# A change to a kernel

A Trainium2 kernel in raw Bass. Each change is traced through the code before it is run; then its result is given, and at the end why.

## The inputs

The reference program's inputs, by name, type and shape:

~~~text
L0_attn_x: float32 [1, 4096, 256]
L0_attn_w_in_local: float32 [768, 256]
L0_attn_b_in_local: float32 [768]
L0_attn_w_out_local: float32 [256, 256]
L0_attn_b_out_local: float32 [256]
L0_attn_w_in_global: float32 [768, 256]
L0_attn_b_in_global: float32 [768]
L0_attn_w_out_global: float32 [256, 256]
L0_attn_b_out_global: float32 [256]
L0_ffn_gate_weight: float32 [32, 256]
L0_ffn_e_score_correction_bias: float32 [32]
L0_ffn_experts_gate_up: float32 [32, 256, 256]
L0_ffn_experts_down: float32 [32, 256, 128]
L0_ffn_shared_gate_w: float32 [256, 256]
L0_ffn_shared_up_w: float32 [256, 256]
L0_ffn_shared_down_w: float32 [256, 256]
~~~

## The kernel

This version passes the check below. Parts that the changes do not touch are left out, as marked.

~~~python
from contextlib import ExitStack
import numpy as np
import concourse.bass as bass
from concourse import mybir
F32 = mybir.dt.float32
I32 = mybir.dt.int32
U32 = mybir.dt.uint32
ALU = mybir.AluOpType
ACT = mybir.ActivationFunctionType
X_AXIS = mybir.AxisListType.X
P = 128
D = 256
KC = D // P
T = 4096
NT = T // P
E = 32
I = 128
# ... lines 18 to 24 left out
SEG = 64
NSEG = T // SEG
HL, HDL = 8, 32
HG, HDG = 4, 64
# ... lines 29 to 31 left out
CAP = P + T
# ... lines 33 to 60 left out
class Steps:
    def __init__(self, eng, sem):
        self.eng, self.sem, self.base, self.n = eng, sem, 0, 0
    def rebase(self, base):
        self.base, self.n = base, 0
    def did(self, ins):
        ins.then_inc(self.sem, 1)
        self.n += 1
    def sync(self):
        self.eng.wait_ge(self.sem, self.base + self.n)
    def then(self, ins):
        self.did(ins)
        self.sync()
def build(nc, x_in, gate_t, gate_bias, wgu_in, wdn_in, wsg_in, wsu_in, wsd_in,
          wi_l, bi_l, wo_l, bo_l, wi_g, bi_g, wo_g, bo_g, out):
    ctx = ExitStack()
    with ctx:
        def sb(name, shape, dt=F32):
            return ctx.enter_context(nc.sbuf_tensor(name, shape, dt))
        def sem(name):
            return ctx.enter_context(nc.semaphore(name))
# ... lines 82 to 90 left out
        wol = sb("wol", [P, KC, D])
        wig = sb("wig", [P, KC, 3 * D])
        wog = sb("wog", [P, KC, D])
        bil = sb("bil", [P, 3 * KC])
        big = sb("big", [P, 3 * KC])
        bout = sb("bout", [P, 2, D])
        gbias = sb("gbias", [P, E])
        ident = sb("ident", [P, P])
        ones = sb("ones", [P, P])
        before = sb("before", [P, P])
        share_of = sb("share_of", [P, 2])
        share_rstd = sb("share_rstd", [P, NT, 2])
        minus_mean = sb("minus_mean", [P, NT, 2])
# ... lines 104 to 153 left out
        red = sb("red", [P, D])
        two_sums = [yb[:, 2 * j:2 * j + 2, :] for j in range(2)]
        third_sum = [red[:], sg[:].rearrange("p j i -> p (j i)")]
# ... lines 157 to 166 left out
        def share(*shape):
            n = int(np.prod(shape))
            v = flat[:, at[0]:at[0] + n]
            at[0] += n
# ... lines 171 to 178 stand in the diff
        ot = share(D)
        xn2t = [xbt[:], share(2, D)]
        def rows_t(n):
            return xn2t[n // 2 % 2][:, n % 2, :]
# ... lines 183 to 185 left out
        seg_v = flat[:, own_at + P:own_at + 3 * P]
        seg_ot = flat[:, own_at + 3 * P:own_at + 4 * P]
        seg_qk = yb[:, 0, :].rearrange("p (m s) -> p m s", m=4)
        seg_sub = yb[:, 1:3, :].rearrange("p a (h s) -> p (a h) s", h=HG)
        seg_pt = yb[:, 3, :].rearrange("p (h s) -> p h s", h=HG)
        seg_max = sb("seg_max", [NSEG, HG])
        seg_den = sb("seg_den", [NSEG, HG])
        seg_rden = sb("seg_rden", [NSEG, HG])
# ... lines 194 to 196 left out
        psum_ = sb("psum_", [P, HL])
        prob = sb("prob", [P, HL, SEG])
# ... lines 199 to 204 stand in the diff
        ps = ctx.enter_context(nc.psum_tensor("ps", [P, 8, 512], F32))
        ld_x = [sem(f"ld_x{k}") for k in range(3)]
# ... lines 207 to 259 left out
        class CombineSems:
            def __init__(self, n):
# ... lines 262 to 268 left out
                self.red = s("cb_red")
                self.part = s("cb_part")
                self.sum = s("cb_sum")
                self.out = s("cb_out")
        class SumSems:
            def __init__(self):
                s = lambda name: sem(f"{name}_0")
                self.ans = [[s(f"cs_ans{part}_{j}") for j in range(3)] for part in range(2)]
                self.four = s("cs_four")
                self.pair = s("cs_pair")
                self.own = s("cs_own")
                self.sum = s("cs_sum")
        R = [RouteSems(n) for n in range(2)]
        X = [ExpertSems(n) for n in range(2)]
        C0, C1 = SumSems(), CombineSems(1)
        m_w = sem("mean_weights")
        row_b = sem("row_biases")
        row_v = sem("row_vector")
        row_p = sem("row_tensor")
# ... lines 288 to 293 stand in the diff
        a_xts = sem("at_xts")
        a_qk = sem("at_qk")
        a_qks = sem("at_qks")
# ... lines 297 to 300 left out
        a_ex = sem("at_ex")
        a_pr = sem("at_prob")
        a_pt = sem("at_pt")
# ... lines 304 to 307 left out
        a_out = sem("at_out")
        a_x2 = sem("at_x2")
# ... lines 310 to 346 left out
        def sp_route(sp, s, more=None):
# ... lines 348 to 360 left out
        def sp_experts(sp, r, s):
# ... lines 362 to 366 left out
            def body(g, peeled):
                for q in range(4):
                    n = g * 4 + q
                    first = sp.value_load(itab[0:1, bass.ds(n + 2 * P, 1)], min_val=0, max_val=E * CAP - P)
                    if not peeled:
                        sp.wait_ge(s.tx, n - 3)
                        sp.wait_ge(s.pick, n * 2 - 6)
                    sp.dma_start(blk[:, q, :], rows_dram[bass.ds(first, P), :]).then_inc(s.ld[q], 16)
# ... lines 375 to 497 left out
        def pool_sum(pool, s):
            for i in range(NT):
                two = sums_of[i % 3][1]
                pool.wait_ge(s.ans[1][i % 3], 16 * (i // 3 + 1))
                pool.tensor_tensor(two[:, 0:D], two[:, 0:D], two[:, D:], ALU.add).then_inc(s.pair, 1)
        def pool_combine(pool, s):
            def body(i, j):
                for k, sums in enumerate((two_sums[j][:, 0, :], two_sums[j][:, 1, :], third_sum[j])):
                    pool.wait_ge(s.red, i * 2 + (1 if k < 2 else 2))
                    if k:
                        pool.wait_ge(s.part, i * 3 + k)
                    pool.sem_inc(ppassed, 1)
                    pool.tensor_tensor(xtile(i), xtile(i), sums, ALU.add).then_inc(s.part, 1)
            by_pairs(pool, NT, body)
        QK, HD, VO, RT = 4, 5, 6, 7
        T2, OUT = 0, HD
        V0 = D
        RK_ATTEND = 1
        AFTER_S = P
        LG0, RK0 = 2 * P, 2 * P + 2 * E
        def mm(out_, lhs, rhs, start=True, stop=True):
            return nc.tensor.matmul(out_, lhs, rhs, start=start, stop=stop)
# ... lines 520 to 533 left out
        def pe_route_rk(pe, s, p, bank):
# ... lines 535 to 538 left out
            mm(rk(2, 1), ones[:], sel[:, 1, :], start=False).then_inc(s.rk, 1)
# ... lines 540 to 566 left out
            def body(p, k):
                transposed(p + 1, 1 - k)
                positive(pe, s.rkr, p)
                pe_route_rk(pe, s, p, VO)
                for t in range(2):
                    pe_shared_dn(pe, s, p * 2 + t, t)
                gate_up(p + 1)
# ... lines 574 to 585 left out
        def pe_experts(pe, s):
# ... lines 587 to 594 left out
            def tx(n, q):
                pe.wait_ge(s.ld[q], 16 * (n // 4 + 1) if isinstance(n, int) else n * 4 + (16 - 4 * q))
# ... lines 597 to 599 left out
            def step(n, q, m=None):
# ... lines 601 to 613 left out
                if m is None or n >= 2:
# ... lines 615 to 617 left out
                    mm(ps[:, DN + j, 0:D], hbt[:, j, :], wdn[:, bass.ds(e2 * D, D)]).then_inc(s.d, 1)
                if m is None or 1 <= n < NB + 1:
                    pe.wait_ge(s.h, n)
                    pe.transpose(ps[:, HT + 1 - j, 0:P], hb[:, 1 - j, :], ident[:]).then_inc(s.ht, 1)
# ... lines 622 to 635 left out
        def pe_combine(pe, s):
            def gate_up(i, q):
                pe.wait_ge(s.xs[q], 16 * (i // 4 + 1) if isinstance(i, int) else i * 4 + (16 - 4 * q))
# ... lines 639 to 660 left out
        def pe_sum(pe, s):
            def body(i, q):
                j = i % 3
                four = sums_of[j][0]
                pe.wait_ge(s.ans[0][j], 16 * (i // 3 + 1))
                positive(pe, s.sum, i - 3)
                for k in range(4):
                    m = mm(ps[:, q, 0:D], ident[:], four[:, k * D:(k + 1) * D], start=(k == 0), stop=(k == 3))
                m.then_inc(s.four, 1)
            def mean(i):
                pe.wait_ge(m_w, i // 4 + 1)
                for c in range(KC):
                    m = mm(ps[:, MEANS, c * NSEG + 2 * i:c * NSEG + 2 * i + 2], xres[:, i, c * P:(c + 1) * P],
                           share_rstd[:, i, :])
                return m
            for i in range(NT):
# ... lines 677 to 748 stand in the diff
            for m_ in range(2):
                q = 2 * half + m_
                for c in range(KC):
                    m = mm(ps[:, bank, m_ * 2 * P:(m_ + 1) * 2 * P].rearrange("p (t q) -> p t q", t=2),
                           wil[:, c, q * P:(q + 1) * P], xn2t[k][:, :, c * P:(c + 1) * P],
                           start=(c == 0), stop=(c == KC - 1))
            m.then_inc(a_qk, 1)
        def pe_v(pe, i, n):
            positive(pe, a_vs, i)
            for g in range(2):
                for c in range(KC):
                    for half in range(2):
                        m = mm(ps[half * SEG:(half + 1) * SEG, VO, V0 + g * P:V0 + (g + 1) * P],
                               rows_t(n)[:, c * P + g * SEG:c * P + (g + 1) * SEG],
# ... lines 763 to 786 stand in the diff
            pe.sem_inc(a_passed, 1)
            for g in range(2):
                for r in range(4):
                    for half, bank in enumerate((HD, VO)):
                        keys, at_ = slice(half * SEG, (half + 1) * SEG), g * P + r * HDL
                        m = mm(ps[HDL * r:HDL * (r + 1), bank, g * SEG:(g + 1) * SEG],
                               vv[keys, j, at_:at_ + HDL], pt[keys, g * 4 + r, :])
            m.then_inc(a_o, 1)
        def pe_attend(pe, i, j, k, between):
            def turn(place):
# ... lines 797 to 803 stand in the diff
                        a, b = HDL * r, SEG * g
                        keys = slice(j * P + b, j * P + b + SEG)
                        m = mm(ps[b:b + SEG, r, c * SEG:(c + 1) * SEG], qt[k][a:a + HDL, c, keys],
                               kt[a:a + HDL, c, keys])
            m.then_inc(a_s, 1)
            turn("after scores")
            if exists(i - 1):
                pe_mix(pe, i - 1, 1 - j)
            if exists(i + 2 - j):
                pe_qk(pe, i + 4 - j, j, i, 1 - k)
            turn("after qk")
            if exists(i - 1):
                pe_out(pe, i - 1)
            turn("after out")
            if exists(i + 1):
                pe_v(pe, i + 1, 2 * k + j + 1)
            turn("after v")
            if exists(i + 4):
                pe_t2(pe, i + 4)
            turn("before prob")
            pe.wait_ge(a_pr, i + 1)
            if exists(i + 2 - j):
                pe.wait_ge(a_qks, i + 3)
            pe.sem_inc(a_passed, 1)
            for r in range(4):
                for g in range(2):
                    seg = slice(g * SEG, (g + 1) * SEG)
                    m = pe.transpose(ps[:, QK + g, r * SEG:(r + 1) * SEG],
# ... lines 832 to 838 stand in the diff
                        pe.wait_ge(s.ex, p - 1)
                    pe_route_t(pe, s, p * 2 - 2, 2 * (1 - k))
                def ranks():
                    if pair_exists(p - 2):
                        pe.wait_ge(a_ex, min(p * 2 + 2, NT) if isinstance(p, int) else p * 2 + 2)
                        pe_route_rk(pe, s, p - 2, RK_ATTEND)
                def second():
                    pe_route_lg(pe, s, p * 2 - 2, 2 * (1 - k))
                    pe_route_t(pe, s, p * 2 - 1, 2 * (1 - k) + 1)
                def before_prob():
                    ranks()
                    if pair_exists(p - 1):
                        second()
                odd = {}
                odd["before prob"] = before_prob
                if pair_exists(p - 1):
                    odd["after v"] = first
                    odd["last"] = lambda: pe_route_lg(pe, s, p * 2 - 1, 2 * (1 - k) + 1)
# ... lines 857 to 863 stand in the diff
                        pe_mix(pe, NT - 1, 1)
                        pe_out(pe, NT - 1)
                    ranks()
                    if pair_exists(p - 1):
# ... lines 868 to 878 stand in the diff
            act.wait_ge(s.xt, i + 1)
            if s is R[0]:
# ... lines 881 to 883 left out
            act.copy(xnt[:, j, :], ps[:, RT, 0:D]).then_inc(s.xts, 1)
# ... lines 885 to 889 left out
        def act_route_rows(act, s, p, k):
# ... lines 891 to 893 left out
            act.copy(rows[:, 2 * k:2 * k + 2, 0:D], xn[:, 2 * k:2 * k + 2, :]).then_inc(s.rx, 1)
# ... lines 895 to 905 left out
            def body(p, k):
                shared(p)
                transposed(p + 1, 1 - k)
                act_route_rows(act, s, p, k)
            transposed(0, 0)
            pairs_by_two(act, body, NT // 2)
        def act_experts(act, s):
            def xt_copy(n, j):
                act.wait_ge(s.tx, n + 1)
                positive(act, s.gu, n - 1)
                act.copy(xbt[:, j, :], ps[:, TX + j, 0:D]).then_inc(s.xt, 1)
            def step(n, j, m=None):
# ... lines 918 to 921 left out
                if m is None or n >= 1:
                    act.wait_ge(s.ht, n)
                    positive(act, s.d, n - 2)
                    act.copy(hbt[:, 1 - j, :], ps[:, HT + 1 - j, 0:P]).then_inc(s.hts, 1)
# ... lines 926 to 939 left out
            def body(i, j):
                act.wait_ge(s.gu, i + 1)
                positive(act, s.h, i - 1)
                act.activation(ssg[:, j, :], ps[:, j, 0:SI], ACT.Silu).then_inc(s.sg, 1)
            by_pairs(act, NT, body)
# ... lines 945 to 955 stand in the diff
            act.wait_ge(a_v, i + 1)
            positive(act, a_o, i - 1)
            act.copy(vv[:, j, :], ps[:, VO, V0:V0 + D]).then_inc(a_vs, 1)
        def act_qk(act, p, half, k, bank=QK):
            act.wait_ge(a_qk, p * 2 + 1 + half)
            positive(act, a_s, p * 2 - 2 + 2 * half)
            dst = kt if half else qt[k]
            for m_ in range(2):
                b = 2 * half + m_
                a = act.activation(dst[:, m_, :], ps[:, bank, m_ * 2 * P:(m_ + 1) * 2 * P], ACT.Identity,
                                   bias=bil[:, b:b + 1])
            a.then_inc(a_qks, 1)
        def act_heads(act, i):
            act.wait_ge(a_o, i + 1)
            positive(act, a_out, i)
            act.copy(ot.rearrange("p (c q) -> p c q", c=KC), ps[:, HD:VO + 1, 0:P]).then_inc(a_ots, 1)
# ... lines 972 to 981 stand in the diff
            act.copy(pt.rearrange("p (g r) q -> p g (r q)", g=2), ps[:, QK:QK + 2, 0:4 * SEG]).then_inc(a_pts, 1)
        def act_attend(act, i, p, j, k, between):
            def turn(place):
                if place in between:
                    between[place]()
            if exists(i - 1):
                act_prob(act, i - 1)
            turn("first")
# ... lines 990 to 992 left out
            for h in range(HL):
                r, c = h % 4, h // 4
                at_ = 2 * r + c
                a = act.activation(ssub[:, at_, :], ps[:, r, c * SEG:(c + 1) * SEG], ACT.Exp,
                                   bias=nmax[:, h:h + 1], scale=float(HDL) ** -0.5,
                                   accum_out=psum_[:, at_:at_ + 1])
            a.then_inc(a_ex, 1)
            turn("after exp")
# ... lines 1001 to 1004 left out
            turn("after v")
            if exists(i + 4):
                act_xt(act, i + 4, 2 * k + j)
            turn("last")
# ... lines 1009 to 1016 stand in the diff
                    odd["after v"] = lambda: act_route_xt(act, s, p * 2 - 2, 2 * (1 - k))
                def last():
                    if pair_exists(p - 1):
                        act_route_xt(act, s, p * 2 - 1, 2 * (1 - k) + 1)
                    if pair_exists(p - 2):
                        act_route_rows(act, s, p - 2, k)
                odd["last"] = last
                if pair_exists(p):
                    act_attend(act, p * 2, p, 0, k, even)
                    act_attend(act, p * 2 + 1, p, 1, k, odd)
                else:
                    act_route_ex(act, s, p - 2)
                    if p == NT // 2:
                        act_prob(act, NT - 1)
                        act_heads(act, NT - 1)
# ... lines 1032 to 1045 stand in the diff
            st.then(v.tensor_scalar(a, var, EPS, None, ALU.add))
            st.then(v.tensor_scalar(b.bitcast(I32), a.bitcast(I32), 1, None, ALU.arith_shift_right))
            st.then(v.tensor_scalar(y.bitcast(I32), b.bitcast(I32), -1.0, float(MAGIC), ALU.mult, ALU.add))
# ... lines 1049 to 1051 left out
        def newton(st, y, a, b, steps):
            v = nc.vector
            for _ in range(steps):
                st.then(v.tensor_tensor(b, y, y, ALU.mult))
                st.then(v.scalar_tensor_tensor(out=b, in0=b, scalar=-0.5, in1=a, op0=ALU.mult, op1=ALU.mult))
                st.then(v.scalar_tensor_tensor(out=y, in0=b, scalar=1.5, in1=y, op0=ALU.add, op1=ALU.mult))
        def xtile(i):
            return xres[:, bass.ds(i, 1), :].rearrange("p a d -> p (a d)")
        def mean_of(i):
            return mv[:, bass.ds(i, 1), 0:1].rearrange("p a b -> p (a b)")
        def v_statistics(v, st, i, n, steps=3):
            st.sync()
            v.sem_inc(vpassed, 1)
            for t in range(n):
                st.did(v.bn_stats(stats4[:, t, :], xtile(i + t)))
# ... lines 1067 to 1114 left out
        def v_route_ranks(v, st, s, p, bank):
# ... lines 1116 to 1118 left out
            v.tensor_tensor(base[:], ps[:, bank, RK0 + 2 * E:RK0 + 3 * E], base[:], ALU.add).then_inc(s.rkr, 1)
# ... lines 1120 to 1145 left out
        def v_pairs(v, st, body, last, steps, rest=2):
# ... lines 1147 to 1159 left out
        def v_route(v, st, s):
            st.then(v.tensor_copy(base[:], iota_cap[:]))
            def statistics(p):
                if pair_exists(p):
                    v_statistics(v, st, p * 2, 4)
# ... lines 1165 to 1170 left out
            def add_shared(p):
                for t in range(2):
                    v.wait_ge(s.sh_d, p * 2 + t + 1)
                    v.scalar_tensor_tensor(out=xtile(p * 2 + t), in0=ps[:, SHARED_DN + t, 0:D], scalar=HALF,
                                           in1=xtile(p * 2 + t), op0=ALU.mult, op1=ALU.add).then_inc(s.sh_x, 1)
            def body(p, k):
                if pair_exists(p + 1):
                    v_norm(v, s, p + 1, 1 - k, 2 - 2 * k)
                v_route_groups(v, st, s, p)
                v_route_six(v, st, s, p)
                hidden(p)
                v_route_ranks(v, st, s, p, VO)
                v_route_weights(v, st, s, p, k)
                v_route_slots(v, st, s, p, k)
                add_shared(p)
                if isinstance(p, int) and p < 2:
                    v.wait_ge(ld_x[p + 1], 16)
                if k == 0:
                    statistics(p + 2)
# ... lines 1190 to 1231 left out
        def v_experts(v, st, s):
            start = st.base + st.n
            st.rebase(start)
            def pick(n, q):
                v.wait_ge(s.ld[q], 16 * (n // 4 + 1) if isinstance(n, int) else n * 4 + (16 - 4 * q))
# ... lines 1237 to 1274 left out
        def v_sum(v, st, s):
            def own(i):
                v.wait_ge(s.pair, i + 1)
                v.tensor_tensor(xtile(i), sums_of[i % 3][1][:, 0:D], xtile(i), ALU.add).then_inc(s.own, 1)
            def stats_of(i):
                v.wait_ge(s.sum, i + 1)
# ... lines 1281 to 1287 left out
            def roots(g, turn):
                a, b = newt[:, 0, 0:4], newt[:, 1, 0:4]
                if turn == 0:
                    st.sync()
                    st.did(v.tensor_copy(mv[:, bass.ds(g * 4, 4), :], mv4[:]))
                    seed(st, mv4[:, :, 1], rstd4[:], a, b)
                else:
                    newton(st, rstd4[:], a, b, 1)
                    if turn == 3:
                        four = slice(g * 4, g * 4 + 4)
                        st.did(v.tensor_copy(rstd[:, four], rstd4[:]))
                        st.then(v.tensor_tensor(share_rstd[:, four, :],
                                                share_of[:].unsqueeze(1).to_broadcast([P, 4, 2]),
                                                rstd4[:].unsqueeze(2).to_broadcast([P, 4, 2]), ALU.mult))
                        v.scalar_tensor_tensor(out=minus_mean[:, four, :], in0=share_rstd[:, four, :], scalar=-1.0,
                                               in1=mv[:, four, 0:1].to_broadcast([P, 4, 2]),
                                               op0=ALU.mult, op1=ALU.mult).then_inc(m_w, 1)
            def final(i, q):
                v.wait_ge(s.own, i + 1)
                v.wait_ge(s.four, i + 1)
                v.tensor_tensor(xtile(i), ps[:, q, 0:D], xtile(i), ALU.add).then_inc(s.sum, 1)
            def body(g, q):
                i = g * 4 + q
                done, turn = (g - 1, q - 1) if q else (g - 2, 3)
                if exists(i):
# ... lines 1313 to 1333 stand in the diff
            for k, b in enumerate((bil, big)):
                for c in range(KC):
                    v.tensor_copy(bvb[:, k * KC + c, :],
                                  b[:, 2 * KC + c:2 * KC + c + 1].to_broadcast([P, NSEG])).then_inc(row_b, 1)
# ... lines 1338 to 1349 stand in the diff
                positive(v, s.d, i - 1)
                v.tensor_tensor(hsh[:, j, :], ssg[:, j, :], ps[:, j, SI:2 * SI], ALU.mult).then_inc(s.h, 1)
            def final(i, q):
                v.wait_ge(s.part, i * 3 + 3)
                v.wait_ge(s.d, i + 1)
                v.scalar_tensor_tensor(out=xtile(i), in0=ps[:, 2 + q, 0:D], scalar=HALF, in1=xtile(i),
                                       op0=ALU.mult, op1=ALU.add).then_inc(s.sum, 1)
            def body(i, q):
                j = q % 2
                if exists(i + 1):
                    hidden(i + 1, 1 - j)
                v.wait_ge(s.ans[0][j], 16 + visits(i, j, 2, 16))
                positive(v, s.part, i * 3 - 4)
                a = ans[:, j, :].rearrange("p (k d) -> p k d", k=TOPK)
                v.tensor_tensor(two_sums[j], a[:, 0:2, :], a[:, 2:4, :], ALU.add).then_inc(s.red, 1)
                v.wait_ge(s.ans[1][j], 16 + visits(i, j, 2, 16))
                positive(v, s.part, i * 3 - 3)
                v.tensor_tensor(third_sum[j], a[:, 4, :], a[:, 5, :], ALU.add).then_inc(s.red, 1)
                if exists(i - 1):
                    final(i - 1, (q + 3) % 4)
# ... lines 1370 to 1375 left out
            for q in range(4):
                body(NT - 4 + q, q)
# ... lines 1378 to 1416 stand in the diff
                            ALU.subtract, ALU.mult).then_inc(a_xn, 1)
        def v_out(v, i):
            v.wait_ge(a_out, i + 1)
            v.tensor_tensor(xtile(i), ps[:, OUT, D:2 * D], xtile(i), ALU.add).then_inc(a_x2, 1)
        def v_attend(v, st, i, between):
            def turn(place):
                if place in between:
                    between[place]()
            v.wait_ge(a_s, i + 1)
            sview = ps[:, 0:4, 0:2 * SEG].rearrange("p r (c k) -> p r c k", c=2)
            mview = smax[:].rearrange("p (c r) -> p r c", c=2)
            st.then(v.tensor_reduce(mview, sview, X_AXIS, ALU.max))
            v.tensor_scalar(nmax[:], smax[:], -float(HDL) ** -0.5, None, ALU.mult).then_inc(a_max, 1)
# ... lines 1430 to 1435 stand in the diff
            v.tensor_tensor(prob[:], ssub, rden[:].unsqueeze(2).to_broadcast([P, HL, SEG]),
                            ALU.mult).then_inc(a_pr, 1)
            turn("after prob")
# ... lines 1439 to 1445 stand in the diff
                    v.wait_ge(a_x2, p * 2)
                    v_statistics(v, st, p * 2 - 2, 2, 1)
# ... lines 1448 to 1451 left out
                if pair_exists(p - 1):
                    even["last"] = statistics
                if pair_exists(p - 2):
                    even["after max"] = lambda: v_route_groups(v, st, s, p - 2)
                    odd["after prob"] = lambda: v_route_ranks(v, st, s, p - 2, RK_ATTEND)
# ... lines 1457 to 1459 left out
                    odd["last"] = slots
                def middle():
                    if pair_exists(p - 1):
                        normed()
                    if pair_exists(p - 2):
# ... lines 1465 to 1477 stand in the diff
                else:
                    v_route_groups(v, st, s, p - 2)
                    v_route_six(v, st, s, p - 2)
                    if p == NT // 2:
                        v_out(v, NT - 1)
                        statistics()
                        normed()
                    v_route_ranks(v, st, s, p - 2, RK_ATTEND)
# ... lines 1486 to 1496 stand in the diff
        def _(sp):
            load_inputs(sp)
            def more(p):
                if isinstance(p, int):
                    load_dense(sp)
                load_experts(sp, p)
            sp_route(sp, R[0], more)
            sp_experts(sp, R[0], X[0])
            sp_sum(sp, X[0], C0)
            sp_route(sp, R[1])
            sp_experts(sp, R[1], X[1])
            sp_combine(sp, X[1], C1, R[1])
        @block.gpsimd
        def _(pool):
            make_consts(pool)
            pool_route_fours(pool, R[0])
            pool_experts(pool, X[0])
            pool_sum(pool, C0)
            pool_route_paced(pool, R[1])
# ... lines 1516 to 1518 left out
        def _(pe):
            pe.wait_ge(consts, N_CONST)
            pe.wait_ge(ld_gate, 32)
            pe_route(pe, R[0])
            pe.wait_ge(ld_small, N_SMALL)
# ... lines 1524 to 1531 stand in the diff
        @block.scalar
        def _(act):
            act.wait_ge(consts, N_CONST)
            act.activation(sg[:, 0, 0:1], ones[:, 0:1], ACT.Exp)
            act_route(act, R[0])
# ... lines 1537 to 1539 left out
            act_pass_b(act, R[1])
            act_experts(act, X[1])
            act_combine(act, C1)
            for k in range(4):
                n = NT // 4
                act.wait_ge(C1.sum, (k + 1) * n)
# ... lines 1546 to 1549 left out
        def _(v):
            st = Steps(v, vstep)
            v.wait_ge(consts, N_CONST)
# ... lines 1553 to 1560 stand in the diff
def kernel(L0_attn_x, L0_attn_w_in_local, L0_attn_b_in_local, L0_attn_w_out_local, L0_attn_b_out_local,
           L0_attn_w_in_global, L0_attn_b_in_global, L0_attn_w_out_global, L0_attn_b_out_global,
# ... lines 1563 to 1591 left out
~~~

## The check

Each version is built for the chip and then run in the instruction-level simulator with its race detector on. The run must end, and the outputs must be finite and agree with the reference within bounds. A version can fail by a data race, a semaphore race, a deadlock, NaN or inf, wrong values, a read of memory that it has not written, or a refusal by the build. The simulator fills memory that was never written with NaN and refuses most reads of bytes that still belong to an earlier tile.

## Change 1, to the kernel above

~~~diff
--- before.py
+++ after.py
@@ -171,8 +171,8 @@
             if len(shape) == 2:
                 v = v.rearrange("p (a b) -> p a b", a=shape[0])
             return v
-        xn2 = share(D)
-        kt = share(2, 2 * P)
+        xn2 = sb("xn2", [P, D])[:]
+        kt = sb("kt", [P, 2, 2 * P])[:]
         qt = [t[:].rearrange("p j s -> p (j s)").rearrange("p (m n) -> p m n", m=2) for t in (hsh, ssg)]
         ssub = share(HL, SEG)
         pt = share(HL, SEG)
@@ -199,6 +199,7 @@
         rden = sb("rden", [P, HL])
         selt = sb("selt", [NSEG, P])
         glob = sb("glob", [NSEG, D])
+        late = [sb(f"late{t}", [NSEG, P]) for t in range(2)]
         sums_of = [(ans[:, 0, 0:4 * D], ans[:, 0, 4 * D:]), (ans[:, 1, 0:4 * D], ans[:, 1, 4 * D:]),
                    (yb[:].rearrange("p k d -> p (k d)"), vv[:].rearrange("p k d -> p (k d)"))]
         bvb = hsh[:].rearrange("p j s -> p (j s)")[:, 0:2 * KC * NSEG].rearrange("p (k s) -> p k s", k=2 * KC)
@@ -288,6 +289,8 @@
         g_v = sem("glob_vector")
         g_p = sem("glob_tensor")
         g_a = sem("glob_scalar")
+        late_s = sem("late_select")
+        late_p = sem("late_product")
         a_xn = sem("at_xn")
         a_passed = sem("at_passed")
         a_xt = sem("at_xt")
@@ -677,72 +680,84 @@
                 body(i, i % 4)
                 if i >= 10:
                     mean(i - 10)
+                if i in (13, 15):
+                    pe_t2(pe, (i - 13) // 2, EARLY, (i - 13) // 2 * D)
+                if i == 18:
+                    pe_qk(pe, 2, 0, 0, 0)
+                if i == 21:
+                    pe_qk(pe, 2, 1, 0, 0, FIRST_K)
             mean(NT - 10)
             mean(NT - 9)
-            pe_t2(pe, 0)
-            pe_t2(pe, 1)
-            pe_qk(pe, 2, 0, 0, 0)
-            pe_qk(pe, 2, 1, 0, 0, FIRST_K)
+            pe.wait_ge(a_qks, 2)
             pe_v(pe, 0, 0)
             for i in range(NT - 8, NT - 4):
                 mean(i)
-            pe.wait_ge(m_w, NT // 4)
-            mm(ps[:, G2, 0:NSEG], ones[:], minus_mean[:].rearrange("p n g -> p (n g)")).then_inc(g_p, 1)
-            for i in range(NT - 4, NT):
-                m = mean(i)
-            m.then_inc(g_p, 1)
             pe_t2(pe, 2)
-        MEANS, G1, G2 = 5, 5, 7
-        FIRST_K = 1
+            def last_means():
+                pe.wait_ge(m_w, NT // 4)
+                pe.wait_ge(a_xts, 4)
+                mm(ps[:, EARLY, 0:NSEG], ones[:], minus_mean[:].rearrange("p n g -> p (n g)")).then_inc(g_p, 1)
+                for i in range(NT - 4, NT):
+                    m = mean(i)
+                m.then_inc(g_p, 1)
+            return last_means
+        MEANS, EARLY, GL, GS0 = 5, 7, 7, 2
+        GAT = 2 * P
+        FIRST_K = VO
         def pe_row(pe):
             pe.wait_ge(row_v, 1)
             for c in range(KC):
-                mm(ps[0:NSEG, G2, 0:D], bvb[:, c, :], wol[:, c, :], start=(c == 0), stop=False)
-                m = mm(ps[0:NSEG, G2, 0:D], bvb[:, KC + c, :], wog[:, c, :], start=False, stop=(c == KC - 1))
+                mm(ps[0:NSEG, GL, 0:D], bvb[:, c, :], wol[:, c, :], start=(c == 0), stop=False)
+                m = mm(ps[0:NSEG, GL, 0:D], bvb[:, KC + c, :], wog[:, c, :], start=False, stop=(c == KC - 1))
             m.then_inc(row_p, 1)
         def pe_seg_qkv(pe):
             xg = lambda c: seg_t[:, c * NSEG:(c + 1) * NSEG]
             pe.wait_ge(g_v, 1)
             for m_ in range(4):
                 for c in range(KC):
-                    m = mm(ps[:, G2, m_ * NSEG:(m_ + 1) * NSEG], wig[:, c, m_ * P:(m_ + 1) * P], xg(c),
+                    m = mm(ps[:, GL, m_ * NSEG:(m_ + 1) * NSEG], wig[:, c, m_ * P:(m_ + 1) * P], xg(c),
                            start=(c == 0), stop=(c == KC - 1))
-            m.then_inc(g_p, 1)
             for c in range(KC):
-                m = mm(ps[0:NSEG, G1, D:2 * D], xg(c), wig[:, c, 2 * D:3 * D], start=(c == 0), stop=(c == KC - 1))
+                m = mm(ps[0:NSEG, GL, D:2 * D], xg(c), wig[:, c, 2 * D:3 * D], start=(c == 0), stop=(c == KC - 1))
             m.then_inc(g_p, 1)
         def pe_seg_scores(pe):
-            pe.wait_ge(g_v, 2)
-            pe.wait_ge(g_a, 1)
+            pe.wait_ge(g_v, 3)
+            pe.wait_ge(a_ex, 2)
             for h in range(HG):
                 r, c = HDG * (h % 2), h // 2
-                m = mm(ps[0:NSEG, (G1, G2)[h % 2], c * NSEG:(c + 1) * NSEG], seg_qk[r:r + HDG, c, :],
+                m = mm(ps[0:NSEG, GS0 + h % 2, GAT + c * NSEG:GAT + (c + 1) * NSEG], seg_qk[r:r + HDG, c, :],
                        seg_qk[r:r + HDG, 2 + c, :])
             m.then_inc(g_p, 1)
         def pe_seg_prob(pe):
-            pe.wait_ge(g_a, 2)
+            pe.wait_ge(g_a, 1)
             for h in range(HG):
-                m = pe.transpose(ps[0:NSEG, G2, h * NSEG:(h + 1) * NSEG], seg_sub[0:NSEG, h, :],
+                m = pe.transpose(ps[0:NSEG, GL, h * NSEG:(h + 1) * NSEG], seg_sub[0:NSEG, h, :],
                                  ident[0:NSEG, 0:NSEG])
             m.then_inc(g_p, 1)
         def pe_seg_mix(pe):
-            pe.wait_ge(g_v, 4)
+            pe.wait_ge(g_v, 5)
             for h in range(HG):
-                m = mm(ps[0:NSEG, G1, h * HDG:(h + 1) * HDG], seg_pt[0:NSEG, h, :],
+                m = mm(ps[0:NSEG, GL, D + h * HDG:D + (h + 1) * HDG], seg_pt[0:NSEG, h, :],
                        seg_v[0:NSEG, h * HDG:(h + 1) * HDG])
             m.then_inc(g_p, 1)
         def pe_seg_turn(pe):
-            pe.wait_ge(g_v, 5)
+            pe.wait_ge(g_v, 6)
             for c in range(KC):
-                m = pe.transpose(ps[:, G2, c * NSEG:(c + 1) * NSEG], red[0:NSEG, c * P:(c + 1) * P],
+                m = pe.transpose(ps[:, GL, c * NSEG:(c + 1) * NSEG], red[0:NSEG, c * P:(c + 1) * P],
                                  ident[0:NSEG, 0:NSEG])
             m.then_inc(g_p, 1)
         def pe_seg_out(pe):
-            pe.wait_ge(g_v, 6)
+            pe.wait_ge(g_v, 7)
             for c in range(KC):
-                m = mm(ps[0:NSEG, G2, D:2 * D], seg_ot[:, c * NSEG:(c + 1) * NSEG], wog[:, c, :],
+                m = mm(ps[0:NSEG, GL, D:2 * D], seg_ot[:, c * NSEG:(c + 1) * NSEG], wog[:, c, :],
                        start=(c == 0), stop=(c == KC - 1))
             m.then_inc(g_p, 1)
+        def pe_late(pe):
+            pe.wait_ge(g_v, 8)
+            pe.wait_ge(late_s, 2)
+            for t in range(2):
+                m = mm(ps[:, GL, t * D:(t + 1) * D], late[t][:], glob[:])
+            m.then_inc(late_p, 1)
         def pe_qk(pe, n, half, done, k, bank=QK):
             pe.wait_ge(a_xts, n)
             positive(pe, a_pts, done)
@@ -763,24 +778,27 @@
                                wil[:, c, 2 * D + half * P:2 * D + (half + 1) * P],
                                start=(c == 0), stop=(c == KC - 1))
             m.then_inc(a_v, 1)
-        def pe_t2(pe, i):
+        def pe_t2(pe, i, bank=T2, at_=AFTER_S):
             pe.wait_ge(a_xn, i + 1)
             positive(pe, a_ex, i - 3)
             positive(pe, a_xts, i)
             for c in range(KC):
-                m = pe.transpose(ps[:, T2, AFTER_S + c * P:AFTER_S + (c + 1) * P],
-                                 xn2[:, c * P:(c + 1) * P], ident[:])
+                m = pe.transpose(ps[:, bank, at_ + c * P:at_ + (c + 1) * P], xn2[:, c * P:(c + 1) * P], ident[:])
             m.then_inc(a_xt, 1)
         def pe_out(pe, i):
             pe.wait_ge(a_ots, i + 1)
             positive(pe, a_x2, i)
+            first = isinstance(i, int) and i < 2
             for c in range(KC):
-                mm(ps[:, OUT, D:2 * D], ot[:, c * P:(c + 1) * P], wol[:, c, :],
-                   start=(c == 0), stop=False)
+                m = mm(ps[:, OUT, D:2 * D], ot[:, c * P:(c + 1) * P], wol[:, c, :],
+                       start=(c == 0), stop=first and c == KC - 1)
             pe.wait_ge(a_sel, i + 1)
-            if isinstance(i, int) and i == 0:
-                pe.wait_ge(g_v, 7)
-            mm(ps[:, OUT, D:2 * D], selt[:], glob[:], start=False, stop=True).then_inc(a_out, 1)
+            if first:
+                m.then_inc(a_out, 1)
+            else:
+                if isinstance(i, int) and i == 2:
+                    pe.wait_ge(g_v, 8)
+                mm(ps[:, OUT, D:2 * D], selt[:], glob[:], start=False, stop=True).then_inc(a_out, 1)
         def pe_mix(pe, i, j):
             pe.wait_ge(a_pts, i + 1)
             pe.wait_ge(a_vs, i + 1)
@@ -797,7 +815,13 @@
                 if place in between:
                     between[place]()
             pe.wait_ge(a_qks, i + 2 - j)
-            pe.wait_ge(a_xts, min(i + 4, NT) if isinstance(i, int) else i + 4)
+            if isinstance(i, int) and i == 0:
+                pe.wait_ge(a_xts, 3)
+                pe.wait_ge(C0.sum, NT)
+            else:
+                pe.wait_ge(a_xts, min(i + 4, NT) if isinstance(i, int) else i + 4)
+            if isinstance(i, int) and i == 2:
+                pe.wait_ge(g_v, 4)
             for c in range(2):
                 for g in range(2):
                     for r in range(4):
@@ -832,7 +856,7 @@
                                      prob[seg, 2 * r:2 * r + 2, :].rearrange("p h k -> p (h k)"), ident[seg, seg])
             m.then_inc(a_pt, 1)
             turn("last")
-        def pe_pass_b(pe, s):
+        def pe_pass_b(pe, s, last_means):
             def body(p, k):
                 def first():
                     if pair_exists(p - 2):
@@ -857,7 +881,12 @@
                 if pair_exists(p - 3):
                     pe.wait_ge(s.rkr, p - 2)
                 if pair_exists(p):
-                    pe_attend(pe, p * 2, 0, k, beside_first if isinstance(p, int) and p == 0 else {})
+                    even = {}
+                    if isinstance(p, int) and p < 2:
+                        even, more = beside[2 * p], beside[2 * p + 1]
+                        odd = {place: (lambda a=odd.get(place), b=more.get(place): [f() for f in (a, b) if f])
+                               for place in ("after scores", "after qk", "after v", "before prob", "last")}
+                    pe_attend(pe, p * 2, 0, k, even)
                     pe_attend(pe, p * 2 + 1, 1, k, odd)
                 else:
                     if p == NT // 2:
@@ -868,11 +897,11 @@
                         first()
                         second()
                         odd["last"]()
-            beside_first = {"after scores": lambda: pe_seg_scores(pe), "after qk": lambda: pe_seg_prob(pe),
-                            "after v": lambda: pe_seg_mix(pe), "before prob": lambda: pe_seg_turn(pe),
-                            "last": lambda: pe_seg_out(pe)}
-            pe_seg_qkv(pe)
-            pe_t2(pe, 3)
+            beside = [{"after scores": lambda: pe_t2(pe, 3, EARLY, 0), "before prob": last_means},
+                      {"after scores": lambda: pe_seg_qkv(pe), "before prob": lambda: pe_seg_scores(pe)},
+                      {"after scores": lambda: pe_seg_prob(pe), "after qk": lambda: pe_seg_mix(pe),
+                       "after v": lambda: pe_seg_turn(pe), "before prob": lambda: pe_seg_out(pe),
+                       "last": lambda: pe_late(pe)}, {}]
             pairs_by_two(pe, body, NT // 2 + 2)
         def act_route_xt(act, s, i, q):
             j = q % 2
@@ -945,11 +974,13 @@
         def act_exp_table(act, x):
             act.wait_ge(x.h, NB)
             act.activation(sg[:, 0, 0:1], ones[:, 0:1], ACT.Exp)
-        def act_seg_v(act):
-            act.wait_ge(g_p, 4)
-            act.copy(seg_v[0:NSEG, :], ps[0:NSEG, G1, D:2 * D]).then_inc(g_a, 1)
+        def act_late(act):
+            for t in range(2):
+                act.copy(late[t][:].rearrange("s (g t) -> s g t", g=2),
+                         ident[0:NSEG, 2 * t:2 * t + 2].unsqueeze(2).to_broadcast([NSEG, 2, SEG])
+                         ).then_inc(late_s, 1)
         def act_seg_exp(act):
-            act.wait_ge(g_v, 3)
+            act.wait_ge(g_v, 4)
             act.activation(seg_sub[0:NSEG, 0:HG, :], seg_sub[0:NSEG, HG:2 * HG, :], ACT.Exp,
                            scale=float(HDG) ** -0.5).then_inc(g_a, 1)
         def act_v(act, i, j):
@@ -972,10 +1003,10 @@
             act.copy(selt[:].rearrange("s (g t) -> s g t", g=2),
                      ident[0:NSEG, bass.ds(i * 2, 2)].unsqueeze(2).to_broadcast([NSEG, 2, SEG])
                      ).then_inc(a_sel, 1)
-        def act_xt(act, i, n):
+        def act_xt(act, i, n, bank=T2, at_=AFTER_S):
             act.wait_ge(a_xt, i + 1)
             positive(act, a_v, i - 3)
-            act.copy(rows_t(n), ps[:, T2, AFTER_S:AFTER_S + D]).then_inc(a_xts, 1)
+            act.copy(rows_t(n), ps[:, bank, at_:at_ + D]).then_inc(a_xts, 1)
         def act_prob(act, i):
             act.wait_ge(a_pt, i + 1)
             positive(act, a_o, i)
@@ -1009,8 +1040,8 @@
         def act_pass_b(act, s):
             def body(p, k):
                 even, odd = {}, {}
-                if isinstance(p, int) and p == 0:
-                    even["after exp"] = lambda: act_seg_exp(act)
+                if isinstance(p, int) and p == 1:
+                    even["first"] = lambda: act_seg_exp(act)
                 if pair_exists(p - 2):
                     even["first"] = lambda: act_route_ex(act, s, p - 2)
                 if pair_exists(p - 1):
@@ -1032,14 +1063,15 @@
                         for t in range(2):
                             act_route_xt(act, s, p * 2 - 2 + t, 2 * (1 - k) + t)
                     act_route_rows(act, s, p - 2, k)
-            act_xt(act, 0, 0)
-            act_xt(act, 1, 1)
+            act_late(act)
+            act_xt(act, 0, 0, EARLY, 0)
+            act_xt(act, 1, 1, EARLY, D)
             act_qk(act, 0, 0, 0)
             act_qk(act, 0, 1, 0, FIRST_K)
+            act.wait_ge(C0.own, NT - 2)
             act_v(act, 0, 0)
             act_xt(act, 2, 2)
-            act_seg_v(act)
-            act_xt(act, 3, 3)
+            act_xt(act, 3, 3, EARLY, 0)
             pairs_by_two(act, body, NT // 2 + 2)
         def inverse_root(st, var, y, a, b, steps=3):
             v = nc.vector
@@ -1313,21 +1345,21 @@
                     if exists(i - 2):
                         stats_of(i - 2)
                     own(i)
-                    if i == NT - 1:
-                        v.wait_ge(s.four, NT - 1)
-                        v_xn2(v, 0)
+                    if i in (12, 14):
+                        v_xn2(v, (i - 12) // 2)
                     if exists(i - 2):
                         finish_stats((q + 2) % 4)
                     if exists(i - 1):
                         final(i - 1, (q + 3) % 4)
                 elif i == NT:
+                    v_xn2(v, 2)
                     stats_of(NT - 2)
                     finish_stats(2)
                 if 0 <= done < NT // 4:
                     roots(done, turn)
                 if i == NT:
                     final(NT - 1, 3)
-                    v_xn2(v, 1)
+                    v_xn2(v, 3)
                     stats_of(NT - 1)
                     finish_stats(3)
             v.wait_ge(ld_small, N_SMALL)
@@ -1338,12 +1370,16 @@
             v.wait_ge(row_b, 2 * KC)
             v.sem_inc(row_v, 1)
             v.wait_ge(row_p, 1)
-            st.then(v.tensor_tensor(glob[:], ps[0:NSEG, G2, 0:D], bout[0:NSEG, 0, :], ALU.add))
+            st.then(v.tensor_tensor(glob[:], ps[0:NSEG, GL, 0:D], bout[0:NSEG, 0, :], ALU.add))
             st.did(v.tensor_tensor(glob[:], glob[:], bout[0:NSEG, 1, :], ALU.add))
-            for g in range(NT // 4 + 1):
+            for g in range(NT // 4):
                 for q in range(4):
                     body(g, q)
-            body(NT // 4 + 1, 0)
+            body(NT // 4, 0)
+            def last_roots():
+                for turn in range(4):
+                    roots(NT // 4 - 1, turn)
+            return last_roots
         def v_combine(v, st, s):
             def hidden(i, j):
                 v.wait_ge(s.sg, i + 1)
@@ -1378,39 +1414,45 @@
             final(NT - 1, 3)
         def v_seg_means(v, st):
             v.wait_ge(g_p, 1)
-            st.then(v.tensor_copy(seg_v[:, 0:NSEG], ps[:, G2, 0:NSEG]))
+            st.then(v.tensor_copy(seg_v[:, 0:NSEG], ps[:, EARLY, 0:NSEG]))
             v.wait_ge(g_p, 2)
             v.tensor_tensor(seg_t.rearrange("p (c s) -> p c s", c=KC),
                             ps[:, MEANS, 0:KC * NSEG].rearrange("p (c s) -> p c s", c=KC),
                             seg_v[:, 0:NSEG].unsqueeze(1).to_broadcast([P, KC, NSEG]), ALU.add).then_inc(g_v, 1)
-        def v_seg_qk(v):
+        def v_seg_qkv(v):
             v.wait_ge(g_p, 3)
-            v.tensor_tensor(seg_qk, ps[:, G2, 0:4 * NSEG].rearrange("p (m t) -> p m t", m=4),
+            v.tensor_tensor(seg_qk, ps[:, GL, 0:4 * NSEG].rearrange("p (m t) -> p m t", m=4),
                             big[:, 0:4].unsqueeze(2).to_broadcast([P, 4, NSEG]), ALU.add).then_inc(g_v, 1)
+            v.tensor_copy(seg_v[0:NSEG, :], ps[0:NSEG, GL, D:2 * D]).then_inc(g_v, 1)
         def v_seg_scores(v, st):
-            v.wait_ge(g_p, 5)
-            sview = ps[0:NSEG, G1:G2 + 1:G2 - G1, 0:2 * NSEG].rearrange("p r (c k) -> p r c k", c=2)
+            v.wait_ge(g_p, 4)
+            sview = ps[0:NSEG, GS0:GS0 + 2, GAT:GAT + 2 * NSEG].rearrange("p r (c k) -> p r c k", c=2)
             mview = seg_max[:].rearrange("p (c r) -> p r c", c=2)
             st.then(v.tensor_reduce(mview, sview, X_AXIS, ALU.max))
             v.tensor_tensor(seg_sub[0:NSEG, HG:2 * HG, :].rearrange("p (c r) k -> p r c k", c=2), sview,
                             mview.unsqueeze(3).to_broadcast([NSEG, 2, 2, NSEG]), ALU.subtract).then_inc(g_v, 1)
         def v_seg_prob(v, st):
-            v.wait_ge(g_p, 6)
+            v.wait_ge(g_p, 5)
             v.tensor_copy(seg_pt[0:NSEG, :, :],
-                          ps[0:NSEG, G2, 0:HG * NSEG].rearrange("p (h q) -> p h q", h=HG)).then_inc(g_v, 1)
+                          ps[0:NSEG, GL, 0:HG * NSEG].rearrange("p (h q) -> p h q", h=HG)).then_inc(g_v, 1)
             st.then(v.tensor_reduce(seg_den[:], seg_sub[0:NSEG, 0:HG, :], X_AXIS, ALU.add))
             st.then(v.reciprocal(seg_rden[:], seg_den[:]))
         def v_seg_mix(v):
-            v.wait_ge(g_p, 7)
+            v.wait_ge(g_p, 6)
             v.tensor_tensor(red[0:NSEG, :].rearrange("p (h d) -> p h d", h=HG),
-                            ps[0:NSEG, G1, 0:D].rearrange("p (h d) -> p h d", h=HG),
+                            ps[0:NSEG, GL, D:2 * D].rearrange("p (h d) -> p h d", h=HG),
                             seg_rden[:].unsqueeze(2).to_broadcast([NSEG, HG, HDG]), ALU.mult).then_inc(g_v, 1)
         def v_seg_turn(v):
+            v.wait_ge(g_p, 7)
+            v.tensor_copy(seg_ot, ps[:, GL, 0:KC * NSEG]).then_inc(g_v, 1)
+        def v_seg_out(v):
             v.wait_ge(g_p, 8)
-            v.tensor_copy(seg_ot, ps[:, G2, 0:KC * NSEG]).then_inc(g_v, 1)
-        def v_seg_out(v):
-            v.wait_ge(g_p, 9)
-            v.tensor_tensor(glob[:], ps[0:NSEG, G2, D:2 * D], glob[:], ALU.add).then_inc(g_v, 1)
+            v.tensor_tensor(glob[:], ps[0:NSEG, GL, D:2 * D], glob[:], ALU.add).then_inc(g_v, 1)
+        def v_late(v, st):
+            v.wait_ge(late_p, 1)
+            v.wait_ge(a_x2, 2)
+            for t in range(2):
+                st.did(v.tensor_tensor(xtile(t), ps[:, GL, t * D:(t + 1) * D], xtile(t), ALU.add))
         def v_xn2(v, i):
             positive(v, a_xt, i)
             v.tensor_scalar(xn2, xtile(i), mean_of(i), rstd[:, bass.ds(i, 1)],
@@ -1430,6 +1472,7 @@
             turn("after max")
             if exists(i - 1):
                 v_out(v, i - 1)
+            turn("after out")
             v.wait_ge(a_ex, i + 1)
             positive(v, a_pt, i)
             st.then(v.reciprocal(rden[:], psum_[:]))
@@ -1439,7 +1482,7 @@
             if exists(i + 5):
                 v_xn2(v, i + 5)
             turn("last")
-        def v_pass_b(v, st, s):
+        def v_pass_b(v, st, s, last_roots):
             def body(p, k):
                 even, odd = {}, {}
                 def statistics():
@@ -1465,13 +1508,22 @@
                         v_route_six(v, st, s, p - 2)
                 odd["after max"] = middle
                 if isinstance(p, int) and p == 0:
-                    def prob_and_mix():
-                        v_seg_prob(v, st)
-                        v_seg_mix(v)
-                    even["after max"] = lambda: v_seg_scores(v, st)
-                    even["after prob"] = prob_and_mix
-                    even["last"] = lambda: v_seg_turn(v)
-                    odd["after max"] = lambda: v_seg_out(v)
+                    def roots_and_rows():
+                        last_roots()
+                        v_xn2(v, 4)
+                    even["after max"] = roots_and_rows
+                    even["after prob"] = lambda: v_seg_means(v, st)
+                    odd["after max"] = lambda: v_seg_qkv(v)
+                    odd["after prob"] = lambda: v_seg_scores(v, st)
+                if isinstance(p, int) and p == 1:
+                    def out_and_late():
+                        v_seg_out(v)
+                        v_late(v, st)
+                        statistics()
+                    even["after max"] = lambda: v_seg_prob(v, st)
+                    even["after out"] = lambda: v_seg_mix(v)
+                    even["after prob"] = lambda: v_seg_turn(v)
+                    even["last"] = out_and_late
                 if pair_exists(p):
                     v_attend(v, st, p * 2, even)
                     v_attend(v, st, p * 2 + 1, odd)
@@ -1486,11 +1538,6 @@
                     v_route_weights(v, st, s, p - 2, k)
                     v_route_slots(v, st, s, p - 2, k)
             st.then(v.tensor_copy(base[:], iota_cap[:]))
-            v_seg_means(v, st)
-            v_xn2(v, 2)
-            v_seg_qk(v)
-            v_xn2(v, 3)
-            v_xn2(v, 4)
             v_pairs(v, st, body, NT // 2 + 2, 2 * (ROUTE_STEPS + 16 + 4), rest=4)
         out_tiles = out.rearrange("b (n p) d -> p (b n) d", p=P)
         @block.sync
@@ -1524,8 +1571,8 @@
             pe_table(pe, X[0])
             pe_experts_run(pe, X[0])
             pe_row(pe)
-            pe_sum(pe, C0)
-            pe_pass_b(pe, R[1])
+            last_means = pe_sum(pe, C0)
+            pe_pass_b(pe, R[1], last_means)
             pe_table(pe, X[1])
             pe_experts_run(pe, X[1])
             pe_combine(pe, C1)
@@ -1553,8 +1600,8 @@
             v_route(v, st, R[0])
             v_table(v, st, R[0], X[0])
             v_experts(v, st, X[0])
-            v_sum(v, st, C0)
-            v_pass_b(v, st, R[1])
+            last_roots = v_sum(v, st, C0)
+            v_pass_b(v, st, R[1], last_roots)
             v_table(v, st, R[1], X[1])
             v_experts(v, st, X[1])
             v_combine(v, st, C1)
~~~

### Trace

1. Hunks in order.
 - 171: `xn2` (1 KiB) and `kt` (2 KiB) become own SBUF tensors; later `share` offsets in `flat` fall by 768 floats.
 - 199, 288: `late[2]` (512 B each); semaphores `late_s`, `late_p`.
 - 677: `pe_sum` interleaves `pe_t2` 0, 1 (bank EARLY=7) and `pe_qk` (banks 4 and FIRST_K=VO=6). It returns `last_means`, which writes banks 7 and MEANS=5. Segment attention moves to bank 7 and to banks 2, 3 at columns 256 and up. `pe_late` is new.
 - 763: `pe_t2` takes a bank; `pe_out` drops the `glob` product for tiles 0, 1.
 - 797: `pe_attend` 0 waits a_xts 3 and C0.sum; `pe_attend` 2 waits g_v 4.
 - 832-868: `beside` tables for pairs 0, 1.
 - 945-1032: ACT gets `act_late`, loses `act_seg_v`; `act_seg_exp` moves to pair 1; `act_v` follows a wait on C0.own.
 - 1313-1338: V makes rows 0-3 inside `v_sum` and returns `last_roots`.
 - 1378-1486: V segment steps renumbered and spread over pairs 0, 1; `v_late` is new.
 - 1524, 1553: the returned closures are passed on.

2. Space and `flat`: growth is 4 KiB per partition; the total and `own_at` are left out, so no sum is formed. `xn2` is written by `v_xn2` and `kt` by `act_qk` before PE reads them.

3. Early rows: is tile 0's rstd ready at V trip 12? Group 0 takes roots turns 0-2 at i=5, 6, 7 and turn 3 at i=8, with `st.then` after the `rstd` copy. Yes. PE at i=13 waits a_xn 1. At i=15 `pe_t2` 1 waits a_xn 2 and a_xts 1, so ACT has left bank 7. V at i=14 waits a_xt 1, which PE gives at i=13. No cycle.

4. `pe_qk` at i=18 and 21 writes banks 4 and 6, outside the sums' banks 0-3. `pe.wait_ge(a_qks, 2)` precedes `pe_v` into bank 6. Could `act_v` overwrite `vv` as a sum buffer? Slot 2 is last used at i=29 (29 % 3 = 2); its `own` makes the count 30 = NT-2, exactly the value waited for.

5. `pe_t2` 2 writes bank 0. Its a_xn 3 comes at V trip 32, after `final(28)` read bank 0. Scores 0 write banks 0-3 after `a_xts` 3 and C0.sum 32. `v_xn2(3)` waits a_xt 3. PE reaches that after mean(27), whose m_w 7 comes from `roots(6, 3)` before `v_xn2(3)` in the same trip. That closes.

6. Counters. g_p: 1 shift, 2 means, 3 qkv, 4 scores, 5 prob, 6 mix, 7 turn, 8 out. V waits 1 to 8. g_v: 1 means, 2 and 3 qk and v, 4 scores, 5 pt, 6 mix, 7 turn, 8 out. PE waits 1, 3, 5, 6, 7, 8; ACT waits 4. g_a is 1. The numbers agree with no gap.

7. Segment scores in banks 2, 3: PE waits a_ex 2, so ACT has read scores 1. Scores 2 wait g_v 4, so V has read the segment scores. Heads h%2 use separate row tiles and separate banks. Clean.

8. Bank 5 after `last_means`. PE at i=0 runs `turn("before prob")`, which calls `last_means`: `mean(i)` for 28..31 writes `ps[:, MEANS, ...]`, bank 5; columns 0-127 hold all the means, and g_p becomes 2. What writes bank 5 next, and has V read the means by then?

9. `pe_mix` 0 writes HD=5 at columns 0-127 during i=1. It follows "after scores", where `pe_seg_qkv` waits `g_v` 1. That access is ordered.

10. An earlier writer exists in i=0 itself. Right after "before prob" come `pe.wait_ge(a_pr, i + 1)` and `pe.wait_ge(a_qks, i + 3)`. Then `pe.transpose(ps[:, QK + g, r * SEG:(r + 1) * SEG], ...)` runs for g in 0, 1. With QK=4, g=1 is bank 5, and r=0..3 covers columns 0-255 on all 128 partitions. `act_prob` confirms the layout by reading `ps[:, QK:QK + 2, 0:4 * SEG]`. These transposes land on the means.

11. Does either wait imply V has read them? In `v_attend` the `prob` product carries `.then_inc(a_pr, 1)`, and only afterwards comes `turn("after prob")`, which for p=0 is `v_seg_means`. So a_pr=1 is raised before V reads bank 5. a_qks is raised by ACT's `act_qk`, which does not wait on g_v. The first PE wait on g_v is in `pe_seg_qkv`, in i=1, after the transposes. No edge orders V's `ps[:, MEANS, 0:KC * NSEG]` read before PE's write.

12. Can V win in practice? V first copies bank 7, waits through `st.then`, and then reads bank 5, while PE may transpose as soon as a_pr and a_qks allow. Winning would not supply an edge either. The Trainium skill's PSUM page says a TensorE write and a VectorE access to one bank and quadrant at once is a collision and is not arbitrated. In the old code `v_seg_means` ran ahead of the attention loop, and `pe_seg_qkv` waited on g_v 1 before any transpose.

13. Remaining places. `pe_late` waits g_v 8 and late_s 2; `v_late` waits late_p and a_x2 2 and is followed by the `st.sync()` in `v_statistics`. `pe_out(2)` at PE i=3 waits g_v 8, given at V i=2 "last"; no cycle. The body of `pe_route_t`, the next bank 7 writer, is left out. `even["last"]` for p=1 still calls `statistics`, and the dict comprehension binds the old `odd` through default arguments.

14. Ranking: the unordered pair on bank 5 (PE prob transposes for tile 0 against `v_seg_means`) is present on every schedule. Wrong segment means would be its consequence, but the race detector should meet the access pair first. No build fault or deadlock shows in the printed lines. The forecast is a data race.

Verdict before the run: it fails with a data race (chance of passing: 4 in 100).

### Result

The version failed with a data race.

~~~text
PsumBankConflict: PSUM bank conflict (core 0): DVE READ(ps) and the earlier PE WRITE(ps) both use PSUM bank 5, partitions 0-31, and nothing orders them: the earlier instruction is PE instruction #2105 and engine DVE is only synchronized with PE instructions through #2097.
Prior Instruction I-2735 :  PE Matmult out=[dt.float32@ps_set+2752:[[4096, 128], [1, 64]]] in=[dt.float32@ident_set+8256:[[128, 64], [1, 64]], dt.float32@prob_set+33152:[[512, 64], [1, 128]]] start_tensor_calc=True stop_tensor_calc=True is_transpose=True tile_size=(64, 128) tile_position=(64, 0)  update:S[at_pt]++1
Current Instruction I-6980 : DVE TensorTensor wait:S[glob_tensor]>=2 out=[dt.float32@ans_set+2560:[[3072, 128], [1, 128]]] in=[dt.float32@ps_set+2560:[[4096, 128], [1, 128]], dt.float32@ans_set+2688:[[3072, 128], [0, 2], [1, 64]]] op=AluOpType.add  update:S[glob_vector]++1
~~~

## Trying a fix

Steps 10 and 11 found this fault. Prior PE transpose #2105 (I-2735, `at_pt`) is tile 0's last; DVE I-6980, waiting `glob_tensor` 2, is `v_seg_means` reading bank 5, synchronized only through #2097. PE needs `g_v` 1 before those transposes.

~~~diff
--- before.py
+++ after.py
@@ -847,4 +847,6 @@
             turn("before prob")
             pe.wait_ge(a_pr, i + 1)
+            if isinstance(i, int) and i == 0:
+                pe.wait_ge(g_v, 1)
             if exists(i + 2 - j):
                 pe.wait_ge(a_qks, i + 3)
~~~

`g_v` 1 comes from V's read of the means, so PE overwrites bank 5 only afterwards. No cycle shows: `last_means` has already raised `g_p` to 2, and V reaches `v_seg_means` without `a_pt` for tile 0. No count or space changes. The remaining risk is a later fault in pairs 0 and 1, which the first run never reached; the printed waits on banks 2, 3 and 7 look complete. Chance of passing: 82 in 100.

The patched version passed the check.

The pass confirms the missing order: tile 0's prob transposes now wait for V's read of the means, and the numbering and bank use that the first run left untested also hold in the simulator; the patched version was not run on a chip. This cures the fault. It gives up the overlap of those transposes with `v_seg_means` and leaves the `g_v` 1 wait in `pe_seg_qkv` redundant. The printed code shows no second place to mend.

## Why change 1 failed

A writer that overwrites data in a PSUM bank which another engine has still to read must be ordered after the last such read, here by a wait on something raised by or after it; a write to other columns of the same bank and quadrants must be ordered before or after that read. `a_pr` comes from V's `prob` product, ahead of that read in V's program, so it cannot stand for it.

Before the change, `pe_seg_qkv` ran ahead of the attention loop, and its wait for `g_v` 1 covered every prob transpose.

A chip is exposed too (not run): the means can be overwritten before the read.

The trace in hindsight. The forecast was right, by the real cause; steps 10 and 11 decided it.

Step 12's "before any transpose" is too wide: in the old code `pe_t2` 0 to 2 transposed before `pe_seg_qkv`. All the prob transposes came after its `g_v` 1 wait.

Step 6's list of PE's waits on `g_v` is short by one: `pe_attend` 2 also waits for 4, as step 7 says. The other numbers recount correctly, among them 768 floats, 4 KiB, own count 30, `m_w` 7 and the order of the `g_p` and `g_v` increments.

The space total and `pe_route_t` rested on left-out lines. The patched version keeps both, as well as the early rows, the segment scores and `pe_late`, so in the simulator those doubts close.

To carry over. When work that parks data in a PSUM bank is moved into a loop that reuses the bank, find the next writer of that bank and quadrant on an engine other than the reader's, in the same iteration or a later one, and check that some wait before it covers the reader's completion; here `a_pr` was raised before the read.
